# A change to a kernel

A Trainium2 kernel in raw Bass. Each change is traced through the code before it is run; then its result is given, and at the end why.

## The inputs

The reference program's inputs, by name, type and shape:

~~~text
L0_attn_x: float32 [2, 1024, 128]
L0_attn_Wq: float32 [1024, 128]
L0_attn_Wk: float32 [1024, 128]
L0_attn_Wv: float32 [1024, 128]
L0_attn_Wo: float32 [128, 1024]
L0_ffn_weight: float32 [128, 128]
L0_ffn_bias: float32 [128]
L0_ffn_delta_w: float32 [128, 4]
L0_ffn_delta_act: float32 [1]
L1_attn_W_qkv: float32 [128, 384]
L1_attn_b_qkv: float32 [384]
L1_attn_W_proj: float32 [128, 128]
L1_attn_b_proj: float32 [128]
L1_ffn_gate_w: float32 [16, 128]
L1_ffn_Wg: float32 [16, 512, 128]
L1_ffn_Wu: float32 [16, 512, 128]
L1_ffn_Wd: float32 [16, 128, 512]
L1_ffn_Sg: float32 [256, 128]
L1_ffn_Su: float32 [256, 128]
L1_ffn_Sd: float32 [128, 256]
~~~

## The kernel

This version passes the check below. Parts that the changes do not touch are left out, as marked.

~~~python
from contextlib import ExitStack
import numpy as np
import concourse.bass as bass
from concourse import mybir
P = 128
ALU = mybir.AluOpType
ACT = mybir.ActivationFunctionType
AX = mybir.AxisListType.X
F32 = mybir.dt.float32
F32R = mybir.dt.float32r
BF16 = mybir.dt.bfloat16
I32 = mybir.dt.int32
F16 = mybir.dt.float16
HOST_BF16 = mybir.dt.np(BF16)
BATCH, SEQ, D = 2, 1024, 128
TOK = BATCH * SEQ
NT = TOK // P
BT = SEQ // P
BANK = 512
# ... lines 20 to 31 left out
        self.eng, self.sem, self.n = eng, sem, 0
# ... lines 33 to 42 left out
    def wait_normed(self, eng, k, count=4):
        mine = [q for q in range(k + 1) if (q in self.by_vector) == (k in self.by_vector)]
        eng.wait_ge(self.normed_v if k in self.by_vector else self.normed, 4 * len(mine) - 4 + count)
# ... lines 46 to 50 left out
def norm_stats(dve, g, s, k, source=None):
    for t in quarter(k):
        of = g.X[:, t, :] if source is None else source[:, (t % 4) * D:(t % 4 + 1) * D]
# ... lines 54 to 57 left out
def norm_root(act, g, s, k):
    of = slice(4 * k, 4 * k + 4)
    act.wait_ge(s.moments, 4 * k + 4)
    act.activation(g.dev[:, of], g.moments[:, of, 1], ACT.Sqrt, bias=g.eps[:, 0:1]).then_inc(s.dev, 1)
def norm_inverse(dve, g, s, k):
    of = slice(4 * k, 4 * k + 4)
# ... lines 64 to 68 left out
def norm_apply(act, g, s, k, out):
    act.wait_ge(s.shift, k + 1)
    for t in quarter(k):
        act.activation(out[:, t, 0:D], g.X[:, t, :], ACT.Identity, bias=g.shift[:, t:t + 1],
                       scale=g.rdev[:, t:t + 1]).then_inc(s.normed, 1)
# ... lines 74 to 86 left out
def quantize_begin(dve, chain, src, dst, small, nblk, factor):
    amax, scale, rscale = small[:, 0, 0:nblk], small[:, 1, 0:nblk], small[:, 2, 0:nblk]
# ... lines 89 to 105 left out
class QuantFfn:
    def __init__(self, g, sem, name, after, norm_by_vector, next_banks):
        self.g, self.after, self.next_banks = g, after, next_banks
        self.norm, self.next = NormSems(sem, name + "n", norm_by_vector), NormSems(sem, name + "o", (3,))
        (self.chained, self.quanted, self.turned, self.yt, self.mapped, self.updated) = (
            sem(name + "_" + x) for x in "chained quanted turned yt mapped updated".split())
# ... lines 112 to 136 left out
    def turn(self, pe, k):
# ... lines 138 to 141 left out
        for j in range(4):
            at = (k % 2 * 4 + j) * P
            mm = pe.transpose(g.ps[4 + k % 2][:, j * P:(j + 1) * P], g.YN[k // 2][:, at:at + P], g.ident[:, :])
        mm.then_inc(self.turned, 1)
    def keep(self, act, k):
        g = self.g
        act.wait_ge(self.turned, k + 1)
        act.activation(g.XT[:, k * BANK:(k + 1) * BANK], g.ps[4 + k % 2], ACT.Copy).then_inc(self.yt, 1)
    def map(self, pe, k):
        g = self.g
        pe.wait_ge(self.yt, k + 1)
        for j in range(4):
            at = k * BANK + j * P
            mm = pe.matmul(g.ps[6 + k % 2][:, j * D:(j + 1) * D], g.XT[:, at:at + P], g.WQT[:, :], start=False, stop=True,
                           skip_group_check=True)
        mm.then_inc(self.mapped, 1)
    def update(self, act, k):
        act.wait_ge(self.mapped, k + 1)
        act.wait_ge(self.next.stats, 4 * k + 4)
# ... lines 161 to 164 left out
    def next_apply_vector(self, dve, k):
        dve.wait_ge(self.updated, k + 1)
        norm_apply_vector(dve, self.g, self.next, k, self.after)
    def next_turn(self, pe, k):
        if k >= 2:
            pe.wait_ge(self.next.xt, k - 1)
        norm_turn(pe, self.g, self.next, k, self.after, self.g.ps[self.next_banks + k % 2])
    def next_keep(self, act, k):
        norm_keep(act, self.g, self.next, k, self.g.ps[self.next_banks + k % 2])
E1 = 16
H0, DH0 = 16, 64
# ... lines 176 to 201 stand in the diff
def stage_front(nc, g, sem):
    f1, f2 = QuantFfn(g, sem, "ffn0", g.XN, (), 4), QuantFfn(g, sem, "ffn1", g.XNS, (1,), 0)
    y = Shared()
    (y.small, y.ident, y.x0, y.x1, y.consts, y.factors, y.bias, y.chained, y.wq, y.turned, y.wqt, y.logits, y.table) = (
# ... lines 206 to 216 stand in the diff
        OT = sb("OT", [P, PAIRS, TOK])
        WO = sb("WO", [P, PAIRS, D])
        W = sb("Wqkv", [P, 3, P])
        K, Q = sb("K", [P, 2, SEQ]), sb("Q", [P, 2, SEQ])
# ... lines 221 to 229 stand in the diff
        O = g.psum[:, 4 * BANK:6 * BANK]
        J = [g.ps[6], g.ps[7]]
        OUT = [g.psum[:, 2 * b * BANK:2 * (b + 1) * BANK] for b in range(2)]
        row = [slice(0, DH0), slice(DH0, P)]
        w_dram = g.i["c_Wqkv0"]
        last = 2 * PAIRS - 1
        g.qtmp, g.YN = (PR[6][:, :, :].rearrange("p h n -> p (h n)"),
                        [PR[7 + h][:, :, :].rearrange("p h n -> p (h n)") for h in range(2)])
# ... lines 238 to 240 left out
        def heads_out(p, b, at=0, end=SEQ):
            if isinstance(p, int):
                return OT[:, p, b * SEQ + at:b * SEQ + end]
            return OT[:, bass.ds(p, 1), b * SEQ + at:b * SEQ + end].rearrange("p o n -> p (o n)")
        def span(body):
            def run(eng):
                body(0, True)
                with eng.Fori(1, PAIRS - 1) as p:
                    body(p, True)
                body(PAIRS - 1, False)
            return run
        def slot(p, k):
            for n in (2 * k, 2 * k + 1):
                yield 2 * p + n // NU, n // NU, n % NU
        def unit_done(eng, s, u):
            if DIAGS[u]:
# ... lines 257 to 280 stand in the diff
                def next_weights(p):
# ... lines 282 to 308 stand in the diff
                sp.dma_start(W[:, :, :], w_dram[0].rearrange("d (k f) -> d k f", k=3)).then_inc(z.w, 16)
                sp.dma_start(WO[:, :, :], g.i["c_Wo"]).then_inc(z.wo, 16)
                for into, name in g.constants:
                    sp.dma_start(into, g.i[name]).then_inc(y.consts, 16)
# ... lines 313 to 331 stand in the diff
                        for s, b, u in slot(p, k):
                            if DIAGS[u]:
                                mask(s, u)
                        for s, b, u in slot(p, k):
                            add_up(pool, s, b, u, 1, z.summedB)
                pool.memset(g.ones[:, :], 1.0).then_inc(z.ones, 1)
                span(pair)(pool)
            @block.scalar
            def _(act):
# ... lines 341 to 347 stand in the diff
                                   scale=SCALE0 / CLAMP).then_inc(z.clamped, 1)
                def exponent(s, u):
# ... lines 350 to 356 stand in the diff
                    for k in range(SLOTS):
                        for s, b, u in slot(p, k):
# ... lines 359 to 369 stand in the diff
                        half = slice(k % 2 * BANK, (k % 2 + 1) * BANK)
                        into, done = ((Q[:, 0, half], z.query), (K[:, 0, half], z.key),
                                      (V[:, 0, 4 * (k % 2):4 * (k % 2) + 4, :].rearrange("p t f -> p (t f)"), z.value))[k // 2]
                        act.activation(into, J[k % 2], ACT.Copy).then_inc(done, 1)
                for into, name in ((W0, "L0_ffn_weight"), (wfactor, "L0_ffn_delta_w")):
                    act.dma_start(into[:, :], g.i[name]).then_inc(y.small, 16)
                act.dma_start(g.afactor[:, :], g.i["L0_ffn_delta_act"].partition_broadcast(P)).then_inc(y.small, 16)
# ... lines 377 to 380 left out
                act.activation(wfactor[:, :], wfactor[:, :], ACT.Tanh, scale=4.0).then_inc(y.factors, 1)
                act.activation(g.afactor[:, :], g.afactor[:, :], ACT.Tanh, scale=4.0).then_inc(y.factors, 1)
                act.wait_ge(y.factors, 2)
                act.activation(wfactor[:, :], wfactor[:, :], ACT.Exp, scale=0.5 * LN2).then_inc(y.factors, 1)
                act.activation(g.afactor[:, :], g.afactor[:, :], ACT.Exp, scale=0.5 * LN2).then_inc(y.factors, 1)
# ... lines 386 to 390 left out
                act.activation(g.bias4[:, :], g.bias4[:, :], ACT.Copy, scale=0.5).then_inc(y.bias, 1)
# ... lines 392 to 421 left out
                def residual(b):
                    act.wait_ge(z.summed, b + 1)
                    for j in range(2):
                        act.wait_ge(f2.norm.stats, 8 * b + 4 * j + 4)
                        act.activation(f2.flat(2 * b + j), OUT[b][:, j * BANK:(j + 1) * BANK], ACT.Copy).then_inc(z.added, 1)
# ... lines 427 to 429 left out
                act.wait_ge(z.added, 1)
# ... lines 431 to 436 left out
                act.wait_ge(z.added, 4)
# ... lines 438 to 460 left out
            def _(dve):
                def projected(s, b, k):
                    dve.wait_ge(z.projected, 6 * s + k + 1)
                    half = slice(k % 2 * BANK, (k % 2 + 1) * BANK)
                    if k < 2:
                        dve.tensor_copy(Q[:, b, half], J[k % 2]).then_inc(z.query, 1)
                    elif k < 4:
                        dve.tensor_copy(K[:, b, half], J[k % 2]).then_inc(z.key, 1)
# ... lines 469 to 506 stand in the diff
                    quantize_begin(dve, chain, W0[:, :], WQ[:, :], wsmall, NBLK, wfactor[:, :])
                    quantize_steps(dve, chain, WQ[:, :], wtmp[:, :])
                    quantize_round(dve, chain, WQ[:, :], wtmp[:, :])
                    quantize_scale(dve, WQ[:, :], wsmall, 0, NBLK).then_inc(y.wq, 1)
                dve.memset(g.eps[:, :], EPS).then_inc(y.wqt, 1)
                weights()
# ... lines 513 to 520 left out
                dve.wait_ge(y.turned, 1)
# ... lines 522 to 530 left out
                for k in range(2):
                    norm_inverse(dve, g, f1.next, k)
                f1.quant(dve, 1, "round")
                f1.quant(dve, 1, "scale")
                for k in (2, 3):
                    f1.next_stats(dve, k)
                for k in (2, 3):
# ... lines 538 to 546 stand in the diff
                    dve.wait_ge(z.summed, b + 1)
                    for k in (2 * b, 2 * b + 1):
                        norm_stats(dve, g, f2.norm, k, OUT[b][:, k % 2 * BANK:(k % 2 + 1) * BANK])
                summed_stats(0)
                for k in range(2):
                    norm_inverse(dve, g, f2.norm, k)
                dve.wait_ge(z.added, 2)
                norm_apply_vector(dve, g, f2.norm, 1, g.XN)
                dve.wait_ge(z.multiplied, 2 * NU * PAIRS)
                for phase in ("begin", "steps", "round", "scale"):
# ... lines 557 to 562 left out
                f2.quant(dve, 1, "begin")
                for k in range(2):
                    norm_inverse(dve, g, f2.next, k)
                f2.quant(dve, 1, "steps")
                f2.quant(dve, 1, "round")
                f2.quant(dve, 1, "scale")
                for k in (2, 3):
                    f2.next_stats(dve, k)
                for k in (2, 3):
                    norm_inverse(dve, g, f2.next, k)
# ... lines 573 to 652 stand in the diff
                            pe.matmul(OUT[b][:, j * BANK:(j + 1) * BANK], g.ident[:, :], f2.flat(2 * b + j), start=True,
                                      stop=False, skip_group_check=True)
# ... lines 655 to 661 stand in the diff
                def logits(k):
                    if k == 0:
                        pe.wait_ge(z.added, 4)
                        pe.wait_ge(y.consts, 16 * len(g.constants) + 32)
                    pe.wait_ge(f2.next.xt, k + 1)
                    for t in quarter(k):
                        mm = pe.matmul(g.ps[2][:, t * E1:(t + 1) * E1], g.XT[:, t * P:(t + 1) * P], g.gate[:, :],
# ... lines 669 to 672 left out
                pe.transpose(g.ps[7][:, 0:D], WQ[:, :], g.ident[:, :]).then_inc(y.turned, 1)
                pe.wait_ge(y.wqt, 2)
                pe.wait_ge(y.bias, 1)
                pe.wait_ge(z.ones, 1)
# ... lines 677 to 687 left out
                    f1.next_turn(pe, k)
                for k in (2, 3):
                    pe.wait_ge(f1.next.xt, k - 1)
                    f1.turn(pe, k)
                for k in (2, 3):
                    f1.map(pe, k)
# ... lines 694 to 714 stand in the diff
                for k in range(2):
                    f2.turn(pe, k)
                for k in range(2):
                    f2.map(pe, k)
                stir(pe, g, 0, g.XT[:, 0:BANK], 3)
                pe.wait_ge(z.added, 4)
                for k in (2, 3):
                    f2.begin_map(pe, k)
                stir(pe, g, 0, g.XT[:, 0:BANK], 4)
# ... lines 724 to 736 left out
INNER = 4 * D
SHARED = 2 * D
ROW = D + E1
NCH = P // E1
CW = TOK // NCH
HALF = INNER // 2
KB = INNER // P
SEARCH_STEPS, DIGIT = 15, 2
TRIES = 2 ** DIGIT - 1
MULTIPLES, SIGN = np.array([1, 3, 2]), np.int64(-2 ** 31)
# ... lines 747 to 750 left out
PART = E1 // QUARTERS
def stage_experts(nc, g, sem, n, final, prepared):
# ... lines 753 to 758 left out
     z.scaled, z.compared) = (
# ... lines 760 to 767 left out
    z.spread, z.indexed = sem(f"{n}_spread"), sem(f"{n}_indexed")
# ... lines 769 to 771 left out
    z.masked, z.copied, z.copied2, z.written = (sem(n + "_" + x) for x in "masked copied copied2 written".split())
    z.resummed, z.table, z.kept, z.acted, z.odd = (sem(n + "_" + x) for x in "resummed table kept acted odd".split())
    rows_dram = nc.dram_tensor(f"{n}_rows_dram", [TOK, ROW], F32).ap()
    sums = [nc.dram_tensor(f"{n}_{x}_dram", [TOK, D], F32).ap() for x in ("sum", "spare")]
# ... lines 776 to 779 left out
    with ExitStack() as tmp:
        def sb(name, shape, dt=F32):
            return tmp.enter_context(nc.sbuf_tensor(f"{n}_{name}", shape, dt))
        XNS, same, lower, units, moves, iota, tokid, SGU, SD = (
            g.XNS, g.same, g.lower, g.units, g.moves, g.iota, g.tokid, g.SGU, g.SD)
# ... lines 785 to 815 left out
        def totals(i):
            return ps[2 + i % 2][:, CW:CW + (TRIES + 1 if i == 0 else TRIES)]
        lists = [ps[f % 2][0:A16 * PART, 0:A16 * PART] for f in range(QUARTERS)]
        with nc.Block() as block:
# ... lines 820 to 881 left out
            def _(act):
# ... lines 883 to 896 left out
                def shared_half(k):
                    act.wait_ge(z.shareddown, k + 1)
                    act.activation(g.XB[:, 4 * k:4 * k + 4, :].rearrange("p t d -> p (t d)"), ps[k % 2], ACT.Copy,
                                   scale=0.5).then_inc(z.sharedhalf, 1)
# ... lines 901 to 945 left out
            def _(dve):
# ... lines 947 to 950 left out
                for k in range(TRIES):
                    value = int(MULTIPLES[k]) << (DIGIT * (SEARCH_STEPS - 1))
                    last = dve.memset(cand[:, k:k + 1], value if k < TRIES - 1 else value - 2 ** 31)
# ... lines 954 to 970 left out
                for i in range(SEARCH_STEPS):
                    dve.wait_ge(z.stepped, i + 1)
                    for k in range(TRIES - 1):
                        last = dve.tensor_scalar(junk[:, k, :], S2[:, :], cand[:, k:k + 1].bitcast(F32), 0.0, ALU.is_ge,
# ... lines 975 to 977 left out
                    if i == 0:
                        last = dve.tensor_scalar(junk[:, TRIES, :], S2[:, :], 2.0, 0.0, ALU.is_ge, ALU.add,
# ... lines 980 to 1011 left out
                def index(f):
                    dve.wait_ge(z.spread, f + 1)
                    dve.tensor_copy(IDX[:, PART * f:PART * (f + 1), :].rearrange("p e k -> p (e k)"),
                                    spreads[f]).then_inc(z.indexed, 1)
                row = "p q e c -> p q (e c)"
                def places(some):
                    turned = ps[2][:, 0:CW].rearrange("p (q e c) -> p q e c", q=2, c=NCH)
# ... lines 1019 to 1021 left out
                def as_float(first, end):
                    for F, I in ((FA, PA), (FB, PB)):
                        last = dve.tensor_copy(F[:, :, first:end, :, :],
# ... lines 1025 to 1028 left out
                for f in range(QUARTERS):
# ... lines 1030 to 1035 left out
                    of = "p c (a e) -> p c a e"
                    spread = bcast(iota[:, :].rearrange("p (a e) -> p a e", e=PART).unsqueeze(1), wide)
# ... lines 1038 to 1068 left out
                def mask(piece):
                    half, k = piece % 4, piece // 4
# ... lines 1071 to 1098 left out
            def _(pe):
# ... lines 1100 to 1136 left out
                def lifted(i):
                    pe.matmul(totals(i), g.half[:, :], g.offset[:, 0:TRIES + (i == 0)], start=True, stop=False,
                              skip_group_check=True)
# ... lines 1140 to 1182 left out
                def spread(f):
                    pe.wait_ge(z.listcopied, f + 1)
                    for h in range(A16 // 2):
                        mm = pe.matmul(spreads[f], g.spread[0:A16 * PART, h, :], LS[:, f, :, 2 * h:2 * h + 2],
                                       start=(h == 0), stop=(h == A16 // 2 - 1))
                    mm.then_inc(z.spread, 1)
# ... lines 1189 to 1267 left out
UNITS = 2 * BT
HALVES = 2 * STEPS1
KROWS = 9 * DH1
PARTS = 3
PROWS = PARTS * DH1
BROWS = PARTS * 2 * BT
MROW = KROWS + BROWS
KALL = MROW + 2
STACKS = 2
MPARTS = 2
MPRODUCTS = MPARTS * MPARTS * DH1
MROWS = MPRODUCTS + MPARTS * 2 * BT
# ... lines 1280 to 1283 left out
PRS = 4
# ... lines 1285 to 1307 left out
    banks, earlier, latest, singles = {}, {}, {}, 0
# ... lines 1309 to 1318 left out
    return banks, earlier, [latest[h][1] for h in range(4)]
def stage_alibi_attention(nc, g, sem):
    s_, last_norm = NormSems(sem, "at1n", (0, 2)), NormSems(sem, "at1o", (0, 1, 3))
    y, z = Shared(), Shared()
    (y.bscaled, y.projected, y.vdone, y.varea, y.high, y.rest, y.mid, y.split, y.table) = (
        sem("at1p_" + x) for x in "bscaled projected vdone varea high rest mid split table".split())
    (z.factors, z.vzero, z.vready, z.factored, z.maxed, z.reduced, z.halves,
     z.mready, z.mturned, z.mhigh, z.msplit, z.mrows, z.scored, z.exped, z.multiplied, z.taken,
     z.oturned, z.inverted, z.normed, z.yturned, z.yt, z.yt_last, z.out, z.biased, z.added, z.logits, z.table) = (
# ... lines 1328 to 1334 left out
    with ExitStack() as tmp:
        def sb(name, shape, dt=F32):
            return tmp.enter_context(nc.sbuf_tensor("at1_" + name, shape, dt))
        W, bq, bv, WP, HB = g.W1, g.bq, g.bv, g.WP, g.HB
        F = g.XB[:, :, :].rearrange("p (b t) d -> p b (t d)", b=2)
        SPL = sb("SPL", [P, 4, PARTS, SEQ], BF16)
        V = sb("V", [P, NT, D])
        Y = sb("Y", [P, NT, D])
        KS, QS = sb("KS", [P, STACKS, 4, SEQ], BF16), sb("QS", [P, STACKS, 4, SEQ], BF16)
        KM, QM = sb("KM", [P, STACKS, 2, SEQ], BF16), sb("QM", [P, STACKS, 2, SEQ], BF16)
        FAC = sb("FAC", [P, H1, P])
        VG = sb("VG", [P, 2, BT, 4, 32])
        PR = sb("PR", [P, PRS, 4, BANK])
# ... lines 1348 to 1352 left out
        PJ, V_BANKS = [2, 4, 2, 0], [6, 7, 4, 4]
        O = ps[4]
        banks, earlier, wide_last = ring_banks(ring_order())
# ... lines 1356 to 1379 left out
        def max_part_rows(eng, s, sides, done, skip=()):
# ... lines 1381 to 1537 left out
                def take(hs):
                    act.wait_ge(z.multiplied, BT * (hs + 1))
                    wait(act, z.oturned, hs - 1)
                    act.activation(OTS[:, hs % 2, :], O[:, :], ACT.Copy).then_inc(z.taken, 1)
# ... lines 1542 to 1690 left out
                def project(n):
                    side, b = n % 2, n // 2
                    pe.wait_ge(s_.xt, 2 * b + 2)
                    if n == 2:
                        pe.wait_ge(y.rest, 1)
                    for j in range(2):
                        mm = pe.matmul(ps[PJ[n] + j][:, :], W[:, side * D:(side + 1) * D],
                                       g.XT[:, b * SEQ + j * BANK:b * SEQ + (j + 1) * BANK], start=True, stop=True)
                    mm.then_inc(y.projected, 1)
# ... lines 1700 to 1751 left out
                def multiply(gu):
                    s, t, half, J = place(gu)
                    if gu == 0:
                        pe.wait_ge(y.varea, NT // 4)
                    if gu % UNITS == 0:
                        pe.wait_ge(z.vready, s + 1)
                    if J == 0:
                        wait(pe, z.taken, gu // BT)
                    if is_diagonal(gu):
                        pe.wait_ge(z.factored, diagonals(gu))
                    else:
                        pe.wait_ge(z.exped, 2 * gu + 2)
                    for h in range(4):
                        mm = pe.matmul(O[32 * h:32 * h + 32, :], VG[:, s % 2, J, h, :], PR[:, gu % PRS, h, :],
                                       start=(J == 0), stop=(J == BT - 1), skip_group_check=True)
                    mm.then_inc(z.multiplied, 1)
# ... lines 1768 to 1870 left out
def build(nc, i, out):
    with ExitStack() as ctx:
        def sb(name, shape, dt=F32):
            return ctx.enter_context(nc.sbuf_tensor(name, shape, dt))
        held = []
        def sem(name):
            held.append(nc.alloc_semaphore(name))
# ... lines 1878 to 1884 left out
        g.X, g.XN, g.XB = (sb(x, [P, NT, D]) for x in ("X", "XN", "XB"))
        g.XT = sb("XT", [P, TOK])
        g.XNS = sb("XNS", [P, NT, D + E1])
        g.gate = sb("gate", [P, E1])
        g.same, g.lower = sb("same", [P, P], BF16), sb("lower", [P, P], BF16)
        g.half, g.offset = sb("half", [P, P], BF16), sb("offset", [P, TRIES + 1], BF16)
# ... lines 1891 to 1893 left out
        g.own, g.spread = sb("own", [P, PART]), sb("spread", [P, A16 // 2, P], F16)
# ... lines 1895 to 1907 left out
        g.psum = ctx.enter_context(nc.psum_tensor("psum", [P, 8 * BANK], F32))
# ... lines 1909 to 1930 left out
    same = expert[:, None] == expert[None, :]
    a["c_same"] = same.astype(HOST_BF16)
    a["c_lower"] = (same & (chunk[:, None] < chunk[None, :])).astype(HOST_BF16)
    unit = 2 ** (DIGIT * np.arange(SEARCH_STEPS - 1, -1, -1))
# ... lines 1935 to 2003 left out
~~~

## The check

Each version is built for the chip and then run in the instruction-level simulator with its race detector on. The run must end, and the outputs must be finite and agree with the reference within bounds. A version can fail by a data race, a semaphore race, a deadlock, NaN or inf, wrong values, a read of memory that it has not written, or a refusal by the build. The simulator fills memory that was never written with NaN and refuses most reads of bytes that still belong to an earlier tile.

## Change 1, to the kernel above

~~~diff
--- before.py
+++ after.py
@@ -176,26 +176,35 @@
 PAIRS = H0 // 2
 SCALE0 = DH0 ** -0.5
 CLAMP = 50.0
-PIECES = [[(0, 0, 0, 512)], [(0, 0, 512, 512)],
-          [(1, 0, 512, 512)], [(1, 0, 128, 384), (7, 384, 896, 128)],
-          [(2, 0, 512, 512)], [(2, 0, 256, 256), (6, 256, 768, 256)],
-          [(3, 0, 512, 512)], [(3, 0, 384, 128), (5, 128, 640, 384)],
-          [(4, 0, 512, 512)]]
+ORDER = [2, 3, 4, 5, 0, 1, 6, 7]
+BLOCKS = [[(0, 2), (0, 3), (0, 0), (0, 1)], [(0, 4), (0, 5), (0, 6), (0, 7)], [(1, 2), (1, 3), (1, 6), (1, 7)],
+          [(2, 2), (2, 3), (2, 6), (2, 7)], [(3, 4), (3, 5), (3, 6), (3, 7)], [(3, 3), (5, 5), (1, 1), (7, 7)],
+          [(4, 4), (4, 5), (4, 6), (4, 7)], [(1, 4), (1, 5), (5, 6), (5, 7)], [(2, 4), (2, 5), (6, 6), (6, 7)]]
+def runs(blocks, at):
+    found = []
+    for n, (j, i) in enumerate(blocks):
+        q = ORDER.index(i) * P
+        if found and found[-1][0] == j and found[-1][2] + found[-1][3] == q:
+            found[-1][3] += P
+        else:
+            found.append([j, at + n * P, q, P])
+    return found
+PIECES = [(runs(u[0:2], 0), runs(u[2:4], 2 * P)) for u in BLOCKS]
 NU = len(PIECES)
-DIAGS = [[at for J, at, q, w in u if q == P * J] for u in PIECES]
-ADDS = [[(0, 128, (0, 0), None)],
+DIAGS = [[n * P for n, (j, i) in enumerate(u) if j == i] for u in BLOCKS]
+ADDS = [[(256, slice(2, 3), (0, slice(1, 2)), None)],
         [],
-        [(512, 512, (1, 0), (2, 0))],
-        [(128, 384, (0, 128), (3, 0)), (896, 128, None, (3, 384))],
-        [(512, 512, None, (4, 0))],
-        [(256, 256, None, (5, 0)), (768, 256, None, (5, 256))],
-        [(512, 512, None, (6, 0))],
-        [(384, 128, None, (7, 0)), (640, 384, None, (7, 128))],
-        [(512, 512, None, (8, 0))]]
+        [(256, slice(0, 1), (0, slice(0, 1)), (2, slice(0, 1))), (256, slice(3, 4), (1, slice(1, 2)), (2, slice(1, 2)))],
+        [(256, slice(0, 4, 3), None, (3, slice(0, 2)))],
+        [(256, slice(1, 2), (1, slice(0, 1)), (4, slice(0, 1))), (256, slice(3, 4), None, (4, slice(1, 2)))],
+        [(128, slice(1, 8, 2), None, (5, slice(0, 4)))],
+        [(256, slice(1, 4, 2), None, (6, slice(0, 2)))],
+        [(256, slice(1, 4, 2), None, (7, slice(0, 2)))],
+        [(256, slice(1, 4, 2), None, (8, slice(0, 2)))]]
 ADDED = [sum(len(a) for a in ADDS[:u]) for u in range(NU + 1)]
 MASKED = [sum(1 for d in DIAGS[:u] if d) for u in range(NU + 1)]
-ROWS = 32
 SLOTS = NU
+AHEAD = 4
 def wait(eng, sem, value):
     if not (isinstance(value, int) and value <= 0):
         eng.wait_ge(sem, value)
@@ -206,11 +215,12 @@
         sem("st_" + x) for x in "small ident x0 x1 consts factors bias chained wq turned wqt logits table".split())
     z = Shared()
     (z.w, z.ones, z.pooled, z.projected, z.query, z.key, z.value, z.scored, z.clamped, z.exped, z.masked,
-     z.multiplied, z.taken, z.summedA, z.summedB, z.totalled, z.copied, z.spread, z.inverted, z.kept,
-     z.broad, z.scaled, z.wo, z.summed, z.added) = (
+     z.multiplied, z.taken, z.summedA, z.summedB, z.totalled, z.inverted, z.scaled, z.wo, z.summed, z.added, z.passed,
+     z.halved, z.part_projected, z.part_totalled) = (
         sem("at0_" + x) for x in (
         "w ones pooled projected query key value scored clamped exped masked multiplied taken summedA summedB "
-        "totalled copied spread inverted kept broad scaled wo summed added").split())
+        "totalled inverted scaled wo summed added passed "
+        "halved part_projected part_totalled").split())
     with ExitStack() as tmp:
         def sb(name, shape, dt=F32):
             return tmp.enter_context(nc.sbuf_tensor(name, shape, dt))
@@ -221,9 +231,7 @@
         V = sb("V", [P, 2, BT, P])
         PR = [sb(f"PR{u}", [P, 2, BANK]) for u in range(NU)]
         ACC = [g.XN[:, :, :].rearrange("p (h t) d -> p h (t d)", h=2), sb("ACC1", [P, 2, SEQ])]
-        DS, RB = sb("DS", [P, BANK]), g.XB[:, 0:BT, :].rearrange("p t d -> p (t d)")
-        RC = sb("RC", [P, 2, BT])
-        r_dram = nc.dram_tensor("at0_r_dram", [2, SEQ], F32).ap()
+        RB = g.XB[:, 0:BT, :].rearrange("p t d -> p (t d)")
         g.ones = sb("ones", [P, P])
         g.bias4 = sb("bias4", [1, BANK])
         S = [g.psum[:, 2 * k * BANK:2 * (k + 1) * BANK].rearrange("p (h n) -> p h n", h=2) for k in range(2)]
@@ -257,24 +265,30 @@
                 eng.wait_ge(z.masked, MASKED[NU] * s + MASKED[u] + 1)
             else:
                 eng.wait_ge(z.exped, NU * s + u + 1)
+        def split(ap, n):
+            return ap.rearrange("p (x n) -> p x n", n=n)
+        def project_from(side, b, k, rows=slice(0, P)):
+            if side:
+                return g.XT[rows, b * SEQ + k * BANK:b * SEQ + (k + 1) * BANK]
+            return split(g.XT[rows, b * SEQ:(b + 1) * SEQ], 2 * P)[:, slice(0, 4, 3) if k else slice(1, 3), :]
         def add_up(eng, s, b, u, h, done):
             if u == 0:
                 wait(eng, z.totalled, s - 1)
             if ADDS[u]:
                 unit_done(eng, s, u)
-            for k, (to, w, first, second) in enumerate(ADDS[u]):
-                into = ACC[b][:, h, to:to + w]
+            for k, (n, to, first, second) in enumerate(ADDS[u]):
+                into = split(ACC[b][:, h, :], n)[:, to, :]
                 if second is None:
                     if h == 1:
                         eng.sem_inc(z.pooled, 1)
-                    eng.tensor_copy(into, PR[first[0]][:, h, first[1]:first[1] + w]).then_inc(done, 1)
+                    eng.tensor_copy(into, split(PR[first[0]][:, h, :], n)[:, first[1], :]).then_inc(done, 1)
                     continue
                 if first is None:
                     wait(eng, done, ADDED[NU] * s + ADDED[u] + k)
                     old = into
                 else:
-                    old = PR[first[0]][:, h, first[1]:first[1] + w]
-                eng.tensor_tensor(into, old, PR[second[0]][:, h, second[1]:second[1] + w], ALU.add).then_inc(done, 1)
+                    old = split(PR[first[0]][:, h, :], n)[:, first[1], :]
+                eng.tensor_tensor(into, old, split(PR[second[0]][:, h, :], n)[:, second[1], :], ALU.add).then_inc(done, 1)
         with nc.Block() as block:
             @block.sync
             def _(sp):
@@ -282,27 +296,10 @@
                     if isinstance(p, int):
                         return w_dram[p + 1].rearrange("d (k f) -> d k f", k=3)
                     return w_dram[bass.ds(p + 1, 1)].rearrange("o d (k f) -> (o d) k f", k=3)
-                def spread(s):
-                    sp.wait_ge(z.copied, s + 1)
-                    for r in range(4):
-                        sp.dma_start(RC[row[r % 2], r // 2, :], DS[ROWS * r:ROWS * r + 1, :].rearrange("o (p k) -> o p k", k=BT)
-                                     ).then_inc(z.spread, 16)
-                def broadcast(s):
-                    sp.wait_ge(z.inverted, s + 1)
-                    sp.dma_start(r_dram.rearrange("h (p k) -> p h k", k=BT), RC[:, :, :]).then_inc(z.kept, 16)
-                    sp.wait_ge(z.kept, 16 * s + 16)
-                    wait(sp, z.scaled, s)
-                    for h in range(2):
-                        sp.dma_start(RB[row[h], :], r_dram[h, :].partition_broadcast(DH0)).then_inc(z.broad, 16)
                 def pair(p, more):
                     if more:
                         sp.wait_ge(z.projected, 6 * (2 * p + 2))
                         sp.dma_start(W[:, :, :], next_weights(p)).then_inc(z.w, 16)
-                    if not (isinstance(p, int) and p == 0):
-                        spread(2 * p - 1)
-                        broadcast(2 * p - 1)
-                    spread(2 * p)
-                    broadcast(2 * p)
                 for b, loaded in enumerate((y.x0, y.x1)):
                     sp.dma_start(g.X[:, b * BT:(b + 1) * BT, :], g.i["L0_attn_x"][b].rearrange("(t p) d -> p t d", p=P)
                                  ).then_inc(loaded, 16)
@@ -313,19 +310,16 @@
                 for into, name in ((g.bv, "c_bv"), (g.HB, "c_bproj")):
                     sp.dma_start(into[:, :], g.i[name].partition_broadcast(P)).then_inc(y.consts, 16)
                 span(pair)(sp)
-                spread(2 * PAIRS - 1)
-                broadcast(2 * PAIRS - 1)
             @block.gpsimd
             def _(pool):
                 def mask(s, u):
                     pool.wait_ge(z.exped, NU * s + u + 1)
                     pool.sem_inc(z.pooled, 1)
                     v = PR[u][:, :, :].rearrange("p h (i n) -> p (h i) n", n=P)
-                    even = DIAGS[u] == [0, 2 * P]
-                    for at in DIAGS[u][0:1] if even else DIAGS[u]:
-                        blocks = v[:, at // P::2 if even else 4, :]
-                        last = pool.affine_select(out=blocks, in_=blocks, compare_op=ALU.is_ge, fill=0.0, base=0,
-                                                  pattern=[[0, 4 if even else 2], [1, P]], channel_multiplier=-1)
+                    whole = len(DIAGS[u]) == 4
+                    blocks = v if whole else v[:, DIAGS[u][0] // P::4, :]
+                    last = pool.affine_select(out=blocks, in_=blocks, compare_op=ALU.is_ge, fill=0.0, base=0,
+                                              pattern=[[0, 8 if whole else 2], [1, P]], channel_multiplier=-1)
                     last.then_inc(z.masked, 1)
                 def pair(p, more):
                     for k in range(SLOTS):
@@ -341,7 +335,7 @@
                 def clamp(s, b, u):
                     act.wait_ge(z.scored, NU * s + u + 1)
                     wait(act, z.multiplied, NU * (s - 1) + u + 1)
-                    through = ADDED[max(u, 3) + 1] - ADDED[NU]
+                    through = ADDED[max(u, 4) + 1] - ADDED[NU]
                     wait(act, z.summedA, ADDED[NU] * s + through)
                     wait(act, z.summedB, ADDED[NU] * s + through)
                     act.activation(PR[u][:, :, :], S[(b + u) % 2][:, :, :], ACT.Tanh,
@@ -350,7 +344,7 @@
                     act.wait_ge(z.clamped, NU * s + u + 1)
                     act.activation(PR[u][:, :, :], PR[u][:, :, :], ACT.Exp, scale=CLAMP).then_inc(z.exped, 1)
                 def take(s, b, p, half):
-                    act.wait_ge(z.multiplied, NU * s + NU - 1 + half)
+                    act.wait_ge(z.multiplied, NU * s + NU)
                     act.activation(heads_out(p, b, half * BANK, (half + 1) * BANK), O[:, half * BANK:(half + 1) * BANK],
                                    ACT.Copy).then_inc(z.taken, 1)
                 def pair(p, more):
@@ -359,11 +353,6 @@
                             clamp(s, b, u)
                         for s, b, u in slot(p, k):
                             exponent(s, u)
-                        if k == 0 and not (isinstance(p, int) and p == 0):
-                            for half in range(2):
-                                take(2 * p - 1, 1, p - 1, half)
-                        if k in (4, 5):
-                            take(2 * p, 0, p, k - 4)
                 def first_copies(first, end):
                     for k in range(first, end):
                         act.wait_ge(z.projected, k + 1)
@@ -469,38 +458,40 @@
                     else:
                         dve.tensor_copy(V[:, b, 4 * (k % 2):4 * (k % 2) + 4, :].rearrange("p t f -> p (t f)"), J[k % 2]
                                         ).then_inc(z.value, 1)
-                def copy_totals(s):
+                def take(s, b, p):
+                    dve.wait_ge(z.multiplied, NU * s + NU)
+                    for half in range(2):
+                        dve.tensor_copy(heads_out(p, b, half * BANK, (half + 1) * BANK), O[:, half * BANK:(half + 1) * BANK]
+                                        ).then_inc(z.taken, 1)
+                def invert(s):
                     dve.wait_ge(z.totalled, s + 1)
-                    wait(dve, z.spread, 64 * s)
-                    dve.tensor_copy(DS[:, :], J[0]).then_inc(z.copied, 1)
-                def invert(s):
-                    dve.wait_ge(z.spread, 64 * s + 64)
-                    dve.reciprocal(RC[:, :, :], RC[:, :, :]).then_inc(z.inverted, 1)
+                    wait(dve, z.scaled, s)
+                    for j in range(2):
+                        dve.reciprocal(RB[:, j * BANK:(j + 1) * BANK], J[j]).then_inc(z.inverted, 1)
                 def scale(s, b, p):
-                    dve.wait_ge(z.broad, 32 * s + 32)
+                    dve.wait_ge(z.inverted, 2 * s + 2)
                     dve.wait_ge(z.taken, 2 * s + 2)
                     dve.tensor_tensor(heads_out(p, b), heads_out(p, b), RB[:, :], ALU.mult).then_inc(z.scaled, 1)
                 def pair(p, more):
                     first = isinstance(p, int) and p == 0
-                    for k in range(SLOTS):
-                        for s, b, u in slot(p, k):
-                            add_up(dve, s, b, u, 0, z.summedA)
-                        if k < 3 or 4 <= k < 7 and more:
-                            projected(2 * p + 1 + k // 4, 1 - k // 4, 2 * (k % 4))
-                            projected(2 * p + 1 + k // 4, 1 - k // 4, 2 * (k % 4) + 1)
-                        if not first:
-                            if k == 0:
-                                invert(2 * p - 2)
-                            if k == 2:
-                                scale(2 * p - 2, 0, p - 1)
-                            if k == 3:
-                                copy_totals(2 * p - 1)
-                            if k == 5:
-                                invert(2 * p - 1)
-                            if k == 6:
-                                scale(2 * p - 1, 1, p - 1)
-                        if k == 7:
-                            copy_totals(2 * p)
+                    for n in range(2 * NU):
+                        add_up(dve, 2 * p + n // NU, n // NU, n % NU, 0, z.summedA)
+                        if n == 1 and not first:
+                            take(2 * p - 1, 1, p - 1)
+                        if n == 10:
+                            take(2 * p, 0, p)
+                        if n in (1, 3, 5):
+                            projected(2 * p + 1, 1, n - 1)
+                            projected(2 * p + 1, 1, n)
+                        if n in (10, 12, 14) and more:
+                            projected(2 * p + 2, 0, n - 10)
+                            projected(2 * p + 2, 0, n - 9)
+                        if n == 7 and not first:
+                            invert(2 * p - 1)
+                            scale(2 * p - 1, 1, p - 1)
+                        if n == 16:
+                            invert(2 * p)
+                            scale(2 * p, 0, p)
                 def weights():
                     chain = Chain(dve, y.chained)
                     dve.wait_ge(y.factors, 4)
@@ -538,9 +529,6 @@
                     norm_inverse(dve, g, f1.next, k)
                 f1.next_apply_vector(dve, 3)
                 span(pair)(dve)
-                invert(last - 1)
-                copy_totals(last)
-                scale(last - 1, 0, PAIRS - 1)
                 invert(last)
                 scale(last, 1, PAIRS - 1)
                 def summed_stats(b):
@@ -573,80 +561,137 @@
                 f2.next_apply_vector(dve, 3)
             @block.tensor
             def _(pe):
-                def project(s, b, k):
-                    if k == 0:
-                        wait(pe, z.copied, s - 2)
-                        wait(pe, z.value, 2 * s - 1)
-                    elif k == 1:
-                        wait(pe, z.value, 2 * s)
-                    elif k < 4:
-                        pe.wait_ge(z.query, 2 * s + k - 1)
-                    else:
-                        pe.wait_ge(z.key, 2 * s + k - 3)
-                    at = b * SEQ + k % 2 * BANK
+                def project_first(k):
+                    if k in (2, 3):
+                        pe.wait_ge(z.query, k - 1)
+                    elif k > 3:
+                        pe.wait_ge(z.key, k - 3)
                     if k < 4:
                         for c in range(2):
-                            mm = pe.matmul(J[k % 2][row[c], :], W[:, k // 2, row[c]], g.XT[:, at:at + BANK],
+                            mm = pe.matmul(J[k % 2][row[c], :], W[:, k // 2, row[c]], project_from(k // 2, 0, k % 2),
                                            start=True, stop=True, skip_group_check=True)
                     else:
                         for t in range(4):
                             for c in range(2):
-                                first = at + t * P + DH0 * c
+                                first = k % 2 * BANK + t * P + DH0 * c
                                 mm = pe.matmul(J[k % 2][row[c], t * P:(t + 1) * P], g.XT[:, first:first + DH0],
                                                W[:, 2, :], start=True, stop=True, skip_group_check=True)
                     mm.then_inc(z.projected, 1)
+                def passed(s):
+                    if not isinstance(s, int):
+                        pe.sem_inc(z.passed, 1)
+                def project(s, b, side, first):
+                    if first and side == 0:
+                        wait(pe, z.inverted, 2 * s - 4)
+                        pe.wait_ge(z.value, 2 * s)
+                    elif first:
+                        pe.wait_ge((z.query, z.key)[side - 1], 2 * s + 2)
+                    if not first:
+                        pe.wait_ge(z.part_projected, 3 * s + side - 2)
+                    passed(s)
+                    for t in range(4 if side == 2 else 1):
+                        for x in range(2):
+                            rows = row[x if first else 1 - x]
+                            for c in range(2):
+                                if side < 2:
+                                    mm = pe.matmul(J[x][row[c], :], W[rows, side, row[c]], project_from(side, b, x, rows),
+                                                   start=first, stop=not first, skip_group_check=True)
+                                else:
+                                    at = b * SEQ + x * BANK + t * P + DH0 * c
+                                    mm = pe.matmul(J[x][row[c], t * P:(t + 1) * P], g.XT[rows, at:at + DH0], W[rows, 2, :],
+                                                   start=first and t == 0, stop=not first, skip_group_check=True)
+                            if not first and (side < 2 or t == 3):
+                                mm.then_inc(z.projected, 1)
+                    if first:
+                        mm.then_inc(z.part_projected, 1)
                 def scores(s, b, u):
                     if u == 0:
                         pe.wait_ge(z.query, 2 * s + 2)
                         pe.wait_ge(z.key, 2 * s + 2)
                     wait(pe, z.clamped, NU * s + u - 1)
-                    for j, at, q, w in PIECES[u]:
+                    passed(s)
+                    (near, far) = PIECES[u]
+                    joined = len(near) == len(far) == 1 and near[0][0] == far[0][0]
+                    for j, at, q, w in (near if joined else near + far):
                         for h in range(2):
-                            mm = pe.matmul(S[(b + u) % 2][:, h, at:at + w], K[row[h], b, j * P:(j + 1) * P],
-                                           Q[row[h], b, q:q + w], start=True, stop=True)
+                            for c in range(2):
+                                into, of = S[(b + u) % 2][row[c], h, at:at + w], Q[row[h], b, q:q + w]
+                                if joined:
+                                    into = S[(b + u) % 2][row[c], h, :]
+                                    of = split(Q[row[h], b, :], 2 * P)[:, q // (2 * P)::(far[0][2] - q) // (2 * P), :]
+                                mm = pe.matmul(into, K[row[h], b, j * P + DH0 * c:j * P + DH0 * (c + 1)], of,
+                                               start=True, stop=True, skip_group_check=True)
                     mm.then_inc(z.scored, 1)
-                def multiply(s, b, u):
-                    if u == 0:
+                def multiply(s, b, u, swap, first):
+                    if first and u == 0:
                         pe.wait_ge(z.value, 2 * s + 2)
-                    if u < 2:
-                        wait(pe, z.taken, 2 * s - 1 + u)
-                    unit_done(pe, s, u)
-                    for j, at, q, w in PIECES[u]:
+                        wait(pe, z.taken, 2 * s)
+                    if first:
+                        unit_done(pe, s, u)
+                    else:
+                        pe.wait_ge(z.halved, NU * s + u + 1)
+                    passed(s)
+                    for n in range(2):
+                        for side in range(2):
+                            rows = row[side if first != swap else 1 - side]
+                            for j, at, q, w in PIECES[u][side][n:n + 1]:
+                                for h in range(2):
+                                    mm = pe.matmul(O[row[h], q:q + w], V[rows, b, j, row[h]], PR[u][rows, h, at:at + w],
+                                                   start=(first and u == 0), stop=(not first and u == NU - 1),
+                                                   skip_group_check=True)
+                    mm.then_inc(z.halved if first else z.multiplied, 1)
+                def totals(s, b, value, first):
+                    if first:
+                        pe.wait_ge(z.summedA, ADDED[NU] * (s + 1))
+                        pe.wait_ge(z.summedB, ADDED[NU] * (s + 1))
+                        wait(pe, z.inverted, 2 * s)
+                        pe.wait_ge(z.value, value)
+                    else:
+                        pe.wait_ge(z.part_totalled, s + 1)
+                    passed(s)
+                    for j in range(2):
+                        rows = row[j if first else 1 - j]
                         for h in range(2):
-                            mm = pe.matmul(O[row[h], q:q + w], V[:, b, j, row[h]], PR[u][:, h, at:at + w],
-                                           start=(u < 2), stop=(u >= NU - 2), skip_group_check=True)
-                    mm.then_inc(z.multiplied, 1)
-                def totals(s, b, value):
-                    pe.wait_ge(z.summedA, ADDED[NU] * (s + 1))
-                    pe.wait_ge(z.summedB, ADDED[NU] * (s + 1))
-                    pe.wait_ge(z.value, value)
-                    for h in range(2):
-                        for j in range(2):
-                            at = (2 * h + j) * ROWS
-                            mm = pe.matmul(J[0][at:at + ROWS, :], g.ones[:, 0:ROWS], ACC[b][:, h, j * BANK:(j + 1) * BANK],
-                                           start=True, stop=True, skip_group_check=True)
-                    mm.then_inc(z.totalled, 1)
+                            mm = pe.matmul(J[j][row[h], :], g.ones[rows, 0:DH0], ACC[b][rows, h, j * BANK:(j + 1) * BANK],
+                                           start=first, stop=not first, skip_group_check=True)
+                    mm.then_inc(z.part_totalled if first else z.totalled, 1)
                 def pair(p, more):
-                    first = isinstance(p, int) and p == 0
-                    for k in range(SLOTS):
-                        if k + 1 < SLOTS or more:
-                            for s, b, u in slot(p + (k + 1) // SLOTS, (k + 1) % SLOTS):
-                                scores(s, b, u)
-                        if k == 4 and more:
-                            pe.wait_ge(z.w, 16 * p + 32)
-                        if k < 3 or 4 <= k < 7 and more:
-                            project(2 * p + 1 + k // 4, 1 - k // 4, 2 * (k % 4))
-                            project(2 * p + 1 + k // 4, 1 - k // 4, 2 * (k % 4) + 1)
-                        if k == 3 and not first:
-                            totals(2 * p - 1, 1, 4 * p + 4)
-                        if k == 7:
-                            totals(2 * p, 0, 4 * p + (6 if more else 4))
-                        if k == 8 and not more:
-                            pe.wait_ge(z.wo, 16)
-                            pe.wait_ge(z.clamped, 2 * NU * PAIRS)
-                            out(0, 0, 2)
-                        for s, b, u in slot(p, k):
-                            multiply(s, b, u)
+                    begin = isinstance(p, int) and p == 0
+                    def unit(n):
+                        return 2 * p + n // NU, n // NU % 2, n % NU
+                    for n in range(2 * NU if more else 2 * NU - AHEAD):
+                        turned = n == 0 or n == NU and more
+                        if turned:
+                            if n:
+                                pe.wait_ge(z.w, 16 * p + 32)
+                            project(2 * p + 1 + n // NU, 1 - n // NU, 0, True)
+                            scores(*unit(n + AHEAD))
+                        multiply(*unit(n), n % 2 == 1, True)
+                        if turned:
+                            project(2 * p + 1 + n // NU, 1 - n // NU, 0, False)
+                        else:
+                            scores(*unit(n + AHEAD))
+                        multiply(*unit(n), n % 2 == 1, False)
+                        k = n % NU
+                        if 1 <= k <= 4 and (n < NU or more):
+                            project(2 * p + 1 + n // NU, 1 - n // NU, (k + 1) // 2, k % 2 == 1)
+                        if n in (5, 6) and not begin:
+                            totals(2 * p - 1, 1, 4 * p + 4, n == 5)
+                        if n in (14, 15):
+                            totals(2 * p, 0, 4 * p + 6, n == 14)
+                    if not more:
+                        pe.wait_ge(z.wo, 16)
+                        for n in (14, 15, 16):
+                            multiply(*unit(n), False, True)
+                        totals(2 * p, 0, 4 * p + 4, True)
+                        pe.wait_ge(z.clamped, 2 * NU * PAIRS)
+                        out(0, 0, 1)
+                        for n in (14, 15, 16):
+                            multiply(*unit(n), False, False)
+                        multiply(*unit(17), True, True)
+                        totals(2 * p, 0, 4 * p + 4, False)
+                        out(0, 1, 2)
+                        multiply(*unit(17), True, False)
                 def out(b, first, end):
                     if first == 0:
                         for j in range(2):
@@ -655,7 +700,7 @@
                     for p in range(first, end):
                         pe.wait_ge(z.scaled, 2 * p + b + 1)
                         for t in range(BT):
-                            mm = pe.matmul(OUT[b][:, t * P:(t + 1) * P], OT[:, p, b * SEQ + t * P:b * SEQ + (t + 1) * P],
+                            mm = pe.matmul(OUT[b][:, t * P:(t + 1) * P], heads_out(p, b, ORDER.index(t) * P, (ORDER.index(t) + 1) * P),
                                            WO[:, p, :], start=False, stop=(p == PAIRS - 1), skip_group_check=True)
                         if p == PAIRS - 1:
                             mm.then_inc(z.summed, 1)
@@ -694,21 +739,23 @@
                 pe.wait_ge(z.w, 16)
                 pe.wait_ge(f1.updated, 4)
                 for k in range(4):
-                    project(0, 0, k)
+                    project_first(k)
                 for k in (2, 3):
                     f1.next_turn(pe, k)
                 for k in (4, 5):
-                    project(0, 0, k)
-                scores(0, 0, 0)
-                scores(0, 0, 1)
-                pe.wait_ge(f1.next.xt, 4)
+                    project_first(k)
+                for u in range(AHEAD):
+                    scores(0, 0, u)
+                    if u == 1:
+                        pe.wait_ge(f1.next.xt, 4)
                 span(pair)(pe)
-                pe.wait_ge(z.copied, last)
-                totals(last, 1, 2 * last + 2)
-                out(0, 2, PAIRS)
+                out(0, 2, PAIRS - 1)
+                totals(last, 1, 2 * last + 2, True)
+                out(0, PAIRS - 1, PAIRS)
+                totals(last, 1, 2 * last + 2, False)
                 out(1, 0, PAIRS)
                 pe.wait_ge(z.taken, 2 * last + 2)
-                pe.wait_ge(z.copied, last + 1)
+                pe.wait_ge(z.inverted, 2 * last + 2)
                 pe.wait_ge(z.added, 2)
                 for k in range(2):
                     f2.begin_map(pe, k)
~~~

### Trace

1. Hunks in order.
- Tables: `ORDER`, `BLOCKS`, new `PIECES`, `DIAGS`, `ADDS`, `AHEAD = 4`.
- Semaphores: `copied spread kept broad` go; `passed halved part_projected part_totalled` come.
- `DS`, `RC`, `r_dram` go.
- `split`, `project_from`; `add_up` takes strided views.
- Sync: `spread` and `broadcast` go, with their waits.
- Pool `mask`: 2 or 8 blocks.
- ScalarE: `clamp` uses `max(u, 4)`; `take` waits for `NU * s + NU`; its calls leave `pair`.
- VectorE: new `take` (reads O, banks 4, 5), `invert` (reads J, banks 6, 7, writes RB), new schedule; three tail calls go.
- TensorE: `project`, `multiply`, `totals` become two passes over 64-row halves; `scores` uses column halves; new `pair`.
- `out` reads through `ORDER.index(t)`; new prologue and tail.

2. Tables. NU = 9; `DIAGS` is [256, 384] for u=0, [0, 128, 256, 384] for u=5, [256] for u=3, 4, 8, [0] for u=6, empty for u=1, 2, 7. So MASKED[NU] = 6. ADDS lengths 1, 0, 2, 1, 2, 1, 1, 1, 1 give ADDED = [0, 1, 1, 3, 4, 6, 7, 8, 9, 10]. The 36 blocks cover keys 0..i for every query block i.

3. Mask. For u=0, `v[:, 2::4, :]` takes index 2 of each head, block (0,0); index 3, block (0,1), is listed in `DIAGS`? The test `j == i` holds for (0,0) only, so step 2 is corrected: `DIAGS[0]` = [256]. Rechecking the rest: u=3 has (2,2) at 0; u=4 has (3,4), (3,5), (3,6), (3,7), none; u=5 all four; u=6 (4,4) at 0; u=8 (6,6) at 256. MASKED[NU] = 5, and both `mask` and `unit_done` derive from `DIAGS`, so the counts agree. Each single diagonal gives 2 blocks, matching `[0, 2]`.

4. Q layout. `project_from(0, b, 0)` takes 256-chunks 1:3 (blocks 2..5), k=1 takes chunks 0, 3 (blocks 0, 1, 6, 7): this is `ORDER`. Joined `scores`, u=0: near q=0, far q=512, slice `0::2` gives chunks 0, 2. u=1: `1::2` gives 1, 3. u=2: near q=0, far q=768, `0::3`. u=8: near j=2, far j=6, not joined. ACC chunks get first writes at u=0 (chunk 2), u=2 (0, 3), u=4 (1), each before its first `first is None` add. PR[1] is last read at u=4, hence `max(u, 4)`.

5. PSUM flags in `multiply`. O columns 0..511 are bank 4. u=0 first pass: side 0 writes q=0, w=256 (bank 4), side 1 writes q=512 (bank 5), `start=True`, h on separate quadrants: one start per bank and quadrant. Later columns find bits clear and overwrite, as the Trainium skill, "PSUM — Partial Sum Buffer", states. V projection: `start=first and t == 0` follows that same idiom in J[x].

6. Row tiles and banks. That page also warns that two TensorE writes from different row tiles must not meet in one bank and quadrant. Within a pass, do the two sides hit different banks? u=0, 1, 2, 3, 4, 6, 7: near q < 512, far q ≥ 512. u=5: near (3,3) q=128, (5,5) q=384; far (1,1) q=640, (7,7) q=896. u=8: near q=256, far q=768. Side 0 is always bank 4, side 1 bank 5. The second pass flips rows behind `pe.wait_ge(z.halved, NU * s + u + 1)`. Between units: n even first uses side 0 = row[0], second row[1]; n+1 with `swap` true starts on row[1]. n=17 ends on row[0]; the next n=0 starts on row[0]. In the tail, n=13 ends on row[0], 14..16 first use row[0], seconds row[1], and the `halved` waits ask only 9s+6, 9s+7, 9s+8 in turn. So the second pass of unit 14 waits for the first pass of 14 only, while firsts of 15 and 16 also wrote bank 4 from row[0]. Between them stand `totals` and `pe.wait_ge(z.clamped, ...)`, `z.scaled`; the `z.summedA` wait there follows from `exped`, not from `halved`. Step 8 returns to this.

7. Steady counts, p=0. TensorE after prologue: scored 4. n=0: `project(1,1,0,True)` waits value ≥ 2 (`first_copies`), part_projected becomes 1; the second pass waits 3+0-2 = 1. `scores(0,0,4)` waits clamped ≥ 3. n=4 ends side 2, projected = 12. n=5 issues `scores(1,1,0)`: query ≥ 4, copied by VectorE at n=1. ScalarE `clamp(1,1,0)` waits multiplied ≥ 1, summed ≥ 10-4 = 6, free of later TensorE work. n=9: project s=2 waits inverted ≥ 0, value ≥ 4 (VectorE n=5), weights waited through `z.w` 32; `multiply(1,1,0)` waits taken ≥ 2. VectorE issues `take(0,0,0)` at n=10, after `add_up` of s=1 u=0, 1, which need only exped and masked 10th unit; scored ahead. It waits multiplied ≥ 9, done at n=8. n=14: `totals` waits value ≥ 6, copied at VectorE n=14 after `add_up(1,1,5)`; scores of unit 14 came at n=10. `add_up(1,1,0)` waits totalled ≥ 0; `add_up(2,0,0)` waits totalled ≥ 1, given at n=15. No cycle appears. J reuse: `invert(0)` reads J after totalled ≥ 1; project s=3 waits inverted ≥ 2; s=4 waits inverted ≥ 4, `invert(1)` at VectorE n=7. Bank 6 and 7 are both guarded.

8. Last pair, p=7, s=14, 15. VectorE n=16 runs `invert(14)`, waiting totalled ≥ 15. That comes from `totals(14,0,32,False)`, which stands after `pe.wait_ge(z.clamped, 144)`, `multiply(17, first)` waiting masked unit 17. `clamp(15,1,8)` needs multiplied ≥ 135 and summed ≥ 150-0... with through = ADDED[9]-10 = 0: 150, done at the end of s=14. Scores of unit 17 came at n=13. Pool `mask(15,8)` follows its `add_up` of u ≤ 6, no inversion needed. `out(0,0,1)` waits scaled ≥ 1 and writes banks 0, 1 after all clamps. No deadlock. On the step 6 question: `out(0,0,1)` puts 10 full-array matmuls between the row[0] firsts and the row[1] seconds, and matmuls complete in program order, but no semaphore orders firsts 15, 16 against second 14; whether the detector flags that stays possible, not certain.

9. Tail `take` of s=15. VectorE `pair` takes 2p-1 and 2p only, so taken reaches 30. `scale(last)` waits taken ≥ 32. The ScalarE `take` survives as a function; its tail call would be in lines left out, so the printed lines do not settle it. `totals(15, first)` waits inverted ≥ 30, met by `invert(14)`. `out(0,1,2)` and `out(0,2,7)` wait scaled ≤ 13; `out(0,7,8)` waits 15, from `scale(14)`.

10. Remaining hazards. O reuse: taken ≥ 2s before `start=True`. RB: `invert` waits scaled ≥ s. `reciprocal` has one PSUM input, legal. `take` on VectorE reads bank 4 after multiplied 9s+9; the next TensorE write waits for both halves. XB as RB at p=0 is now written by VectorE after totals, later than all of `f1`. `z.passed` is incremented and never waited on in the printed lines.

11. Weighing. No certain fault was found: counts close, flags close, layouts agree. The riskiest new access is the row-tile flip in banks 4 and 5, closed by `pe.wait_ge(z.halved, NU * s + u + 1)` in steady state; the tail ordering of step 8 is a possible race. The forecast is a pass.

Verdict before the run: it passes the check (chance of passing: 62 in 100).

### Result

The version failed with a data race.

~~~text
PsumBankConflict: PSUM bank conflict (core 0): PE WRITE(psum) and the earlier PE WRITE(psum) both use PSUM bank 4, partitions 0-31, and nothing orders them: the earlier instruction is PE instruction #3062 and engine PE is only synchronized with PE instructions through #3057. PSUM collision: two Tensor Engine matmuls from different row tiles (stationary operands at SBUF partitions 0 and 64, tiling mode 64x64) write the same PSUM bank quadrant (partitions 0-63 and 0-63) without ordering. The PE array runs different row tiles of one tiling mode concurrently; on trn2 this is NRT error 1004 (PSUM_COLLISION) at 4 or more fp32 columns per matmul and silently wrong sums at 1-2 columns.
Prior Instruction I-3550 :  PE Matmult wait:S[at0_exped]>=143 out=[dt.float32@psum_set+2304:[[4096, 64], [1, 256]]] in=[dt.float32@PR7_set:[[1024, 64], [1, 256]], dt.float32@V_set+1152:[[2048, 64], [1, 64]]] start_tensor_calc=False stop_tensor_calc=False tile_size=(64, 64) tile_position=(0, 0) 
Current Instruction I-3575 :  PE Matmult wait:S[at0_halved]>=141 out=[dt.float32@psum_set+2176:[[4096, 64], [1, 128]]] in=[dt.float32@PR5_set+65536:[[1024, 64], [1, 128]], dt.float32@V_set+132480:[[2048, 64], [1, 64]]] start_tensor_calc=False stop_tensor_calc=False tile_size=(64, 64) tile_position=(64, 0) 
~~~

## Trying a fix

Step 8 left this open. I-3550 belongs to unit 16 (`exped` 143, row 0), I-3575 to unit 14's second pass (row 64), whose `halved` wait counts only 141. The seconds must follow all three firsts: `NU * (2 * p + 1) + 8` = 143.

~~~diff
--- before.py
+++ after.py
@@ -687,4 +687,5 @@
                         pe.wait_ge(z.clamped, 2 * NU * PAIRS)
                         out(0, 0, 1)
+                        pe.wait_ge(z.halved, NU * (2 * p + 1) + 8)
                         for n in (14, 15, 16):
                             multiply(*unit(n), False, False)
~~~

The wait for 143 covers the first passes of units 14, 15 and 16, so every flip of rows in banks 4 and 5 follows a completed pass. All 143 increments are issued earlier on TensorE, so no deadlock arises. Unit 17 starts on the rows that the seconds used and flips behind 144. The risk left is a second fault that this one hid, such as the last `take` in left-out lines or the strided layouts. Chance of passing: 84 in 100.

The patched version passed the check.

The run confirms that waiting for 143 before the second passes removes the race, and no second fault showed; the patched version was not run on a chip. The patch cures the fault. It gives up only the chance that unit 14's or 15's second pass starts before unit 16's first pass has completed. The printed lines show no other place to mend: elsewhere the flip follows the last first pass issued.

## Why change 1 failed

The rule comes from the Trainium skill, "PSUM — Partial Sum Buffer": different row tiles cannot write one bank at once, and software must synchronize them. Queue order does not count. The earlier version's `multiply` contracted over all 128 rows (`V[:, b, j, row[h]]`), so its writes to O used no row tiles.

On a chip such a collision gives error 1004 by that page. Whether these two would overlap with `totals` and `out(0, 0, 1)` between them was not run.

The trace in hindsight. Steps 6 and 8 reached the pair and then let it go. Step 8 says "no semaphore orders firsts 15, 16 against second 14; whether the detector flags that stays possible, not certain", leaning on "matmuls complete in program order". It took the matmuls of `out(0,0,1)` as a possible stand-in for a wait. The PSUM page that step 6 cited leaves row tiles in one bank to software synchronization, so the missing semaphore order was already the fault. Step 11 should have forecast a failure by a data race.

Other points: step 2 gives false `DIAGS` for u = 0, 3 and 4, which are [256], [0] and empty, and a false MASKED[NU] of 6. Step 3 corrects these; the count is 5 (u = 0, 3, 5, 6, 8). The open `take` question of step 9 is no fault: the patched version leaves those lines unchanged and passes.

To carry over. When split-row matmul passes of several units in one tiling mode are batched before the row flip, check that a wait for the semaphore count of the last batched pass into that PSUM bank quadrant, or an explicit drain on TensorE, stands before the first flipped matmul, not only a wait for its own unit. Program order on TensorE does not close this.
